# A change to a kernel

A Trainium2 kernel in raw Bass. Each change is traced through the code before it is run; then its result is given, and at the end why.

## The inputs

From the reference program:

~~~python
kernel_name = 'mk_metaformer_d1_conv_nhwc768_r2_ca2980'
~~~

The reference program's inputs, by name, type and shape:

~~~text
x: float32 [1, 48, 48, 384]
L0_conv_qkv_w: float32 [384, 1152]
L0_conv_qkv_b: float32 [1152]
L0_conv_proj_w: float32 [384, 384]
L0_conv_proj_b: float32 [384]
L0_conv_rel_pos_h: float32 [95, 32]
L0_conv_rel_pos_w: float32 [95, 32]
L0_ffn_Wg: float32 [384, 8]
L0_ffn_bg: float32 [8]
L0_ffn_W1: float32 [8, 384, 1536]
L0_ffn_b1: float32 [8, 1536]
L0_ffn_W2: float32 [8, 1536, 384]
L0_ffn_b2: float32 [8, 384]
~~~

## The kernel

This version passes the check below. Parts that the changes do not touch are left out, as marked.

~~~python
from contextlib import ExitStack
import concourse.bass as bass
from concourse import mybir
F32 = mybir.dt.float32
F32R = mybir.dt.float32r
ACT = mybir.ActivationFunctionType
ALU = mybir.AluOpType
AX = mybir.AxisListType
P = 128
SIDE = 48
S = SIDE * SIDE
C = 384
KC = C // P
HEADS = 12
HD = C // HEADS
TILES = S // P
TB = 384
BLOCKS = S // TB
TPB = TB // P
QK_TILES = 2 * KC
HPT = P // HD
REL = 2 * SIDE - 1
VW = 2 * HD + 1
# ... lines 24 to 26 left out
def phase_qkv(nc, x, qkv_w, qkv_b, qkv_b_t, qk_hi_d, qk_lo_d, v_d):
    GT = 6
    LN_STEPS = 7
    with ExitStack() as ctx:
        def sb(name, shape, dt=F32):
            return ctx.enter_context(nc.sbuf_tensor(name, shape, dt))
        def sem(name):
            return ctx.enter_context(nc.semaphore(name))
        x_sb = sb("x_sb", [P, TILES, C])
        xn = [sb(f"xn{i}", [P, TPB, C]) for i in range(2)]
        stats = [sb(f"stats{i}", [P, TPB, 6]) for i in range(2)]
# ... lines 38 to 42 left out
        w_raw = sb("w_raw", [P, KC, 3 * C])
        w_hi = sb("w_hi", [P, KC, 3 * C], F32R)
        w_lo = sb("w_lo", [P, KC, 3 * C], F32R)
# ... lines 46 to 55 left out
        ps_y = ctx.enter_context(nc.psum_tensor("ps_y", [P, 3, 512], F32))
        x_in = [sem(f"x_in{g}") for g in range(TILES // GT)]
        w_in = sem("w_in")
        b_in = sem("b_in")
# ... lines 60 to 62 left out
        w_hi_ok = sem("w_hi_ok")
        w_lo_ok = sem("w_lo_ok")
# ... lines 65 to 73 left out
        y_ok = sem("y_ok")
# ... lines 75 to 78 left out
        block = ctx.enter_context(nc.Block())
# ... lines 80 to 165 left out
            def measured(blk, par):
                for t in range(TPB):
                    last = dve.bn_stats(stats[par][:, t, :], row(blk, t))
                step(last, blk, 1)
                dve.sem_inc(aggr_go, 1)
                for t in range(TPB):
                    last = dve.bn_aggr(mv[par][:, t, :], stats[par][:, t, :])
                step(last, blk, 2)
                dve.tensor_scalar(veps[par][:], mv[par][:, :, 1], LN1_EPS, None, ALU.add).then_inc(ln_step, 1)
# ... lines 175 to 232 left out
        def _(pe):
# ... lines 234 to 271 left out
            projected(BLOCKS - 2, 0)
            projected(BLOCKS - 1, 1, last_block=True)
QB = 2 * TB
QBLOCKS = S // QB
# ... lines 276 to 281 stand in the diff
LOW_LEAD = 2
POOL_EVERY = 3
SHIFT = 12
RING = 4
def one_hots(pool, key_hi, key_rest, hot, done):
    made = 0
    half = SIDE // 2
    column, row, each = [[0, half], [-1, SIDE]], [[-1, half], [0, SIDE]], [[0, half], [0, SIDE]]
    row_mod = [[0, VARIANTS // 2], [-1, VROWS], [0, SIDE]]
    for keys, rows, fills in ((key_hi, P, lambda y: [(-HD, column), (-(HD + SIDE) - y, row)]),
                              (key_rest, TOP, lambda y: [(-2 * HD, column), (-(2 * HD + SIDE), row_mod), (-(TOP - 1), each)])):
# ... lines 293 to 308 left out
def phase_rel(nc, rel_t, qk_hi_d, qk_lo_d, rel_hi_d, rel_lo_d, room, key_hi, key_rest):
    with ExitStack() as ctx:
        def sb(name, shape, dt=F32):
            return ctx.enter_context(nc.sbuf_tensor(name, shape, dt))
        def sem(name):
            return ctx.enter_context(nc.semaphore(name))
# ... lines 315 to 320 left out
        Q_PARTS = 4
# ... lines 322 to 345 left out
        block = ctx.enter_context(nc.Block())
# ... lines 347 to 416 left out
        def _(act):
            act.wait_ge(tab_in, 48)
            act.copy(tab_hi[:], tab_raw[:]).then_inc(tab_hi_ok, 1)
            for g in range(0, GROUPS):
                for f in range(FILLS):
                    a = ORDER[f // (FILLS // 2)]
                    if f % (FILLS // 2) == 0:
                        act.wait_ge(r_out[a], OUTS[a] * (g + 1))
                    act.wait_ge(ps_ok, FILLS * g + f + 2)
                    act.copy(places(out_hi[a], f), results(f % BANKS)).then_inc(r_hi, 1)
        @block.vector
        def _(dve):
            dve.sem_inc(r_lo, BANKS)
            dve.wait_ge(mask_ok, 2)
            dve.wait_ge(tab_hi_ok, 1)
            dve.scalar_tensor_tensor(tab[:], tab_hi[:].bitcast(F32), neg_lo[0:K3, :], tab_raw[:], ALU.mult, ALU.add).then_inc(tab_ok, 1)
            for g in range(0, GROUPS):
                for f in range(FILLS):
                    a = ORDER[f // (FILLS // 2)]
# ... lines 436 to 450 stand in the diff
        p_lo = [sb(f"p_lo{i}", [P, 2, TB], F32R) for i in range(RING)]
        p_both = sb("p_f", [P, 2, 2, TB])
# ... lines 453 to 463 stand in the diff
        ident_ok = sem("ident_ok")
        hi_in = [sem(f"hi_in{i}") for i in range(2)]
        kv_in = [sem(f"kv_in{i}") for i in range(2)]
        rest_in = [sem(f"rest_in{i}") for i in range(QBLOCKS)]
        m_out = sem("m_out")
        hot_ok = sem("hot_ok")
        s_ok = sem("s_ok")
# ... lines 471 to 473 left out
        lo_pool = sem("p_lo_pool")
        pv_ok = sem("pv_ok")
        mm_ok = sem("mm_ok")
        mx_ok = sem("mx_ok")
# ... lines 478 to 480 left out
        acc_a = sem("acc_a")
        acc_d = sem("acc_d")
# ... lines 483 to 491 stand in the diff
            return (par, k + lead) if k + lead < UNITS else (1 - par, k + lead - UNITS)
        def lo_done(h, idx):
            if idx % POOL_EVERY == POOL_EVERY - 1:
                return lo_pool, UNITS // POOL_EVERY * h + idx // POOL_EVERY + 1
# ... lines 496 to 506 left out
        def _(sp):
# ... lines 508 to 530 left out
            def load_max(h, b):
# ... lines 532 to 534 left out
                sp.wait_ge(m_out, 16 * (QBLOCKS * h + b + 1))
                sp.dma_start(query_rest[b][TOP - 1:TOP, :, :].bitcast(F32),
                             row.rearrange("r (a n) -> r a n", a=1).broadcast_to([1, VARIANTS, QB])).then_inc(rest_in[b], 16)
            def store(h, par, b):
                g = (QBLOCKS * par + b) % 2
                sp.wait_ge(acc_a, QBLOCKS * h + b + 2)
                sp.wait_ge(acc_d, QBLOCKS * h + b + 2)
# ... lines 542 to 560 stand in the diff
                load_rest(0, b)
# ... lines 562 to 564 left out
            sp.wait_ge(s_ok, LEAD)
            load_hi(1, 1)
            load_max(0, 2)
# ... lines 568 to 585 stand in the diff
            pool.wait_ge(ident_ok, 1)
            pool.affine_select(out=ident[:], in_=ident[:], compare_op=ALU.not_equal, fill=1.0, base=0,
                               pattern=[[-1, P]], channel_multiplier=1).then_inc(ident_ok, 1)
            one_hots(pool, key_hi[1], key_rest[1], hot, hot_ok)
            def joined(n):
                h, b = n // QBLOCKS, n % QBLOCKS
                g = n % 2
                pool.wait_ge(high_out[g], 16 * (n // 2) + 16)
                pool.dma_start(o_d[h * HD:(h + 1) * HD, b * QB:(b + 1) * QB], o_t[g][HD:2 * HD, :, :].rearrange("r c n -> r (c n)"),
# ... lines 595 to 600 stand in the diff
                        low(pool, UNITS * h + idx, par, idx)
# ... lines 602 to 616 stand in the diff
                tile = slice(s // 3 * P, (s // 3 + 1) * P)
                keys = slice(s % 3 * QB + c * TB, s % 3 * QB + (c + 1) * TB)
                pe.matmul(ps[:, c, 0:TB], query_hi[tp][:, tile], key_hi[tp][:, keys], start=True, stop=True).then_inc(mm_ok, 1)
            def scores(n, par, idx, turn=None):
# ... lines 621 to 631 left out
                last.then_inc(s_ok, 1)
            def pv(h, par, idx):
                j, r = idx % TILES, (2 * par + idx) % RING
                pe.wait_ge(*lo_done(h, idx))
                for part in (p_hi, p_lo):
                    for c in range(2):
# ... lines 638 to 643 stand in the diff
                        pv(h, par, k)
                    up, idx = unit_at(par, k)
                    if not (last and up != par):
# ... lines 647 to 651 left out
                        if turn is not None:
                            pe.wait_ge(neg_ok, QBLOCKS * (h + (turn < 2)) + turn + 1)
# ... lines 654 to 656 left out
                    number = 2 * (UNITS * (h + 1) + k - SHIFT)
                    if maxima:
                        if s == 0:
# ... lines 660 to 673 stand in the diff
                if s >= 3:
                    pe.wait_ge(mx_ok, 2 * (s - 2))
# ... lines 676 to 694 left out
        def _(act):
            def exps(h, par, idx, turn=None):
# ... lines 697 to 701 left out
                if turn is not None:
                    act.copy(neg_mt[turn][:], ps_s[0:6, bank, TB:TB + P]).then_inc(negt_ok, 1)
                if UNITS * h + idx >= 2:
                    act.wait_ge(*(lo_done(h, idx - 2) if idx >= 2 else lo_done(h - 1, idx - 2 + UNITS)))
                act.activation(p_f[idx % 2], ps_s[:, bank:bank + 2, 0:TB], ACT.Exp).then_inc(f_ok, 1)
            def head(h, par, last=False):
                for k in range(UNITS):
                    if k % TILES == TILES - 1:
# ... lines 710 to 719 stand in the diff
            act.sem_inc(acc_a, 1)
            act.sem_inc(f_ok, 2)
            for b in range(2):
                act.wait_ge(turned, b + 1)
                act.copy(neg_mt[b][:], ps_o[0:6, b, 0:P]).then_inc(negt_ok, 1)
# ... lines 725 to 732 left out
        def _(dve):
# ... lines 734 to 737 left out
            def reduce_half(count, s, c):
                dve.wait_ge(mm_ok, 2 * count + c + 1)
                col = s % 3 * 2 + c
                dve.tensor_reduce(mx[s // TILES][:, s // 3 % 6, col:col + 1], ps_m[:, c, 0:TB], AX.X, ALU.max).then_inc(mx_ok, 1)
            def reduce_both(s, ps):
                dve.wait_ge(mm_ok, 2 * s + 2)
# ... lines 744 to 759 stand in the diff
                    if maxima:
                        reduce_half(number, s, 0)
                    up, idx = unit_at(par, k, LOW_LEAD)
                    if not (last and up != par) and idx % POOL_EVERY < POOL_EVERY - 1:
                        low(dve, UNITS * h + k + LOW_LEAD, up, idx)
# ... lines 765 to 770 stand in the diff
                reduce_both(s, [ps_m, ps_s[:, 0:2, :], ps_s[:, 2:4, :]][s % 3])
            for idx in range(LOW_LEAD):
                if idx % POOL_EVERY < POOL_EVERY - 1:
# ... lines 774 to 781 left out
CHUNKS = 3
FCH = FF // CHUNKS
FB = FCH // P
PIECE = KC * FCH
SLOTS = 43
ROWS = SLOTS + 1
PIECES = 2 * CHUNKS
RAWS = 4
MIDDLE = 1.5 * 2.0 ** 30
ROOM_AT = 16512
# ... lines 792 to 797 stand in the diff
    def __init__(self, nc, at, end):
        self.nc, self.at, self.end = nc, at, end
    def __call__(self, name, shape, dt=F32):
        t = self.nc.alloc_sbuf_tensor_at(name, shape, dt, offset=self.at)
        size = 4
        for n in shape[1:]:
            size *= n
        self.at += -(-size // 32) * 32
        assert self.at <= self.end, (name, self.at, self.end)
        return t
def needs(engine, sem, n):
# ... lines 809 to 815 stand in the diff
        self.w1_u, self.b1_t, self.w2_u, self.b2 = w1_u, b1_t, w2_u, b2
        self.out = out[0:S, :]
        self.out_all = out
        self.raw = [sb(f"w_raw{i}_", [P, PIECE]) for i in range(RAWS)]
        self.b1_sb = sb("b1_sb", [P, EXPERTS * FF // P])
# ... lines 821 to 824 left out
        self.at_half = sb("at_half", [1, SLOTS], mybir.dt.int32)
# ... lines 826 to 835 stand in the diff
        self.w_ok = sem("w_ok")
        self.xn_out = [sem(f"xn_out{i}") for i in range(2)]
        self.x1_out = sem("x1_out")
    def load_piece(self, sp, i):
        e, part = i // PIECES, i % PIECES
        src = (self.w1_u, self.w2_u)[part % 2]
        u = e * CHUNKS + part // 2
        sp.dma_start(self.raw[i % RAWS][:], src[u:u + 1, :, :].rearrange("a p n -> (a p) n")).then_inc(self.raw_in[i % RAWS], 16)
    def split_piece(self, engine, i):
        e, part = i // PIECES, i % PIECES
        base = (1 - e % 2) * HALF + part % 2 * (2 * CHUNKS * PIECE) + part // 2 * PIECE
        hi = self.ring[:, base:base + PIECE]
        lo = self.ring[:, base + CHUNKS * PIECE:base + (CHUNKS + 1) * PIECE]
        raw = self.raw[i % RAWS][:]
        engine.wait_ge(self.raw_in[i % RAWS], 16 * (i // RAWS) + 16)
# ... lines 851 to 1007 stand in the diff
            return ctx.enter_context(nc.semaphore(name))
        x1, stats, ident = moe.x1, moe.stats, moe.ident
# ... lines 1010 to 1020 left out
        sb = Place(nc, WORK_AT, FIRST_AT)
# ... lines 1022 to 1030 left out
        before = sb("before", [P, P], F32R)
# ... lines 1032 to 1079 left out
        w_in = sem("g_in")
# ... lines 1081 to 1083 left out
        w_hi_ok = sem("gw_hi_ok")
        w_lo_ok = sem("gw_lo_ok")
        b2_hi_ok = sem("b2_hi_ok")
        b2_lo_ok = sem("b2_lo_ok")
        own = sem("own2")
# ... lines 1089 to 1107 left out
        x1_ok = sem("x1_ok3")
        told_ok = sem("told_ok")
        found_ok = sem("found_ok")
        block = ctx.enter_context(nc.Block())
# ... lines 1112 to 1122 stand in the diff
                sp.dma_start(moe.out.rearrange("(t p) c -> p t c", p=P)[:, tiles, :], x1[:, tiles, :]).then_inc(moe.x1_out, 16)
        @block.gpsimd
        def _(pool):
# ... lines 1126 to 1141 left out
            pool.affine_select(out=before[:], in_=ones_raw[:], compare_op=ALU.is_gt, fill=0.0, base=0,
                               pattern=[[1, P]], channel_multiplier=-1)
            pool.tensor_copy(ones[:], ones_raw[:])
            pool.memset(same_e[:, :, 0:1], 0.0)
            for e in range(1, EXPERTS - 1, 2):
                pool.memset(turn[:, e:e + 1], -1.0)
# ... lines 1148 to 1153 stand in the diff
        @block.tensor
        def _(pe):
# ... lines 1156 to 1262 left out
            def normalised(blk, par):
                for t in range(TPB):
                    tile = bass.ds(TPB * blk + t, 1)
                    last = dve.tensor_scalar(xn[par][:, t, :], x1[:, tile, :].rearrange("p a c -> p (a c)"),
                                             mv[:, tile, 0:1].rearrange("p a c -> p (a c)"), rstd[:, tile],
                                             ALU.subtract, ALU.mult)
                last.then_inc(xn_ok, 1)
# ... lines 1270 to 1369 left out
def phase_experts(nc, xn_d, moe):
    UNITS_F = SLOTS * CHUNKS
    H_RING = 3
    G_RING = 4
    with ExitStack() as ctx:
        def sem(name):
# ... lines 1376 to 1382 stand in the diff
        z_sb = [sb(f"z_sb{i}", [P, FB, P]) for i in range(2)]
        h_f = [sb(f"h_f{i}", [P, FB, P]) for i in range(2)]
# ... lines 1385 to 1389 left out
        ps_o = ctx.enter_context(nc.psum_tensor("ps_o3", [P, 2, 512], F32))
        ps_x = ctx.enter_context(nc.psum_tensor("ps_x", [P, 512], F32))
        x_in = [sem(f"xg_in{i}") for i in range(G_RING)]
# ... lines 1393 to 1401 left out
        y_ok = sem("y_ok4")
        ye_ok = sem("ye_ok")
        sc_out = sem("sc_out")
        block = ctx.enter_context(nc.Block())
        @block.sync
        def _(sp):
            for i in range(PIECES + RAWS, EXPERTS * PIECES):
                sp.wait_ge(moe.w_ok, i - RAWS + 1)
                moe.load_piece(sp, i)
# ... lines 1411 to 1553 left out
        def _(dve):
            for e in range(1, EXPERTS):
                if e == 1:
                    dve.wait_ge(moe.x1_out, 16 * BLOCKS)
                else:
                    end = dve.value_load(moe.ends[0:1, e - 2:e - 1], min_val=1, max_val=CHUNKS * SLOTS)
                for part in range(PIECES):
                    if e > 1:
                        dve.wait_ge(y_ok if part % 2 else z_ok, end + part // 2)
                    moe.split_piece(dve, e * PIECES + part)
def program(nc, x, qkv_w, qkv_b, qkv_b_t, proj_w, proj_b, rel_t, gate_w, gate_b, w1_u, b1_t, w2_u, b2, out):
# ... lines 1565 to 1567 left out
    qk_hi_d = dram("qk_hi_d", [2 * C, S])
    qk_lo_d = dram("qk_lo_d", [2 * C, S])
    v_d = dram("v_d", [HEADS, P, TILES * VW])
    rel_hi_d = dram("rel_hi_d", [HEADS, 2 * SIDE, S])
    rel_lo_d = dram("rel_lo_d", [HEADS, 2 * SIDE, S])
    m_d = dram("m_d", [HEADS, S])
    o_d = dram("o_d", [C, S])
    sums_d = dram("sums_d", [HEADS, S])
    rec_d = dram("rec_d", [HEADS, S])
    xn_d = dram("xn_d", [S, C])
# ... lines 1578 to 1590 stand in the diff
    import numpy as np
# ... lines 1592 to 1616 left out
~~~

## The check

Each version is built for the chip and then run in the instruction-level simulator with its race detector on. The run must end, and the outputs must be finite and agree with the reference within bounds. A version can fail by a data race, a semaphore race, a deadlock, NaN or inf, wrong values, a read of memory that it has not written, or a refusal by the build. The simulator fills memory that was never written with NaN and refuses most reads of bytes that still belong to an earlier tile.

## Change 1, to the kernel above

~~~diff
--- before.py
+++ after.py
@@ -276,6 +276,12 @@
 VARIANTS = TILES // 3
 VROWS = SIDE // VARIANTS
 OALL_HEADS = HEADS - 2
+EARLY = 2 * HPT
+LATE = HEADS - 1 - EARLY
+FIRST_TILE = 26
+SPLITS_AT = [8, 11, 14, 17]
+SCALES_AT = [32, 35, 38, 41, 44, 47]
+LATE_SCALES_AT = [20, 23, 26]
 TOP = 2 * HD + SIDE + VROWS + 1
 UNITS = QBLOCKS * TILES
 LEAD = 3
@@ -436,15 +442,16 @@
                     dve.wait_ge(r_hi, FILLS * g + f + 1)
                     dve.tensor_tensor(places(out_lo[a], f), results(f % BANKS), places(out_hi[a], f).bitcast(F32),
                                       ALU.subtract).then_inc(r_lo, 1)
-def phase_attention(nc, qk_hi_d, qk_lo_d, rel_hi_d, rel_lo_d, v_d, m_d, o_d, sums_d, key_hi0, key_rest0, room):
+def phase_attention(nc, qk_hi_d, qk_lo_d, rel_hi_d, rel_lo_d, v_d, m_d, o_d, sums_d, rec_d,
+                    key_hi0, key_rest0, far, room, x, proj_w, proj_b, x1, stats):
     with ExitStack() as ctx:
         def sb(name, shape, dt=F32):
             return ctx.enter_context(nc.sbuf_tensor(name, shape, dt))
         def sem(name):
             return ctx.enter_context(nc.semaphore(name))
-        query_hi = [sb(f"query_hi{i}", [P, S], F32R) for i in range(2)]
-        key_hi = [key_hi0, sb("key_hi1", [P, S], F32R)]
-        key_rest = [key_rest0, sb("key_rest1", [TOP, S], F32R)]
+        query_hi = [sb("query_hi0", [P, S], F32R), far[2]]
+        key_hi = [key_hi0, far[0]]
+        key_rest = [key_rest0, far[1]]
         query_rest = [sb(f"query_rest{i}", [TOP, VARIANTS, QB], F32R) for i in range(QBLOCKS)]
         val = [sb(f"val{i}", [P, TILES, VW], F32R) for i in range(2)]
         p_hi = [sb(f"p_hi{i}", [P, 2, TB], F32R) for i in range(RING)]
@@ -453,11 +460,25 @@
         p_f = [p_both[:, i, :, :] for i in range(2)]
         hot = p_both[:].rearrange("p i c n -> p (i c n)")[:, 0:S // 2]
         ident = sb("ident2", [P, P])
-        o_all = room[:, 0:KC, :]
         mx = [sb(f"mx{i}", [P, 6, 6]) for i in range(QBLOCKS)]
         neg_m = [sb(f"neg_m{i}", [P, 6]) for i in range(QBLOCKS)]
         neg_mt = [sb(f"neg_mt{i}", [6, P], F32R) for i in range(QBLOCKS)]
-        o_t = [sb(f"o_t{i}", [VW, 2, TB]) for i in range(2)]
+        o_t = [nc.alloc_sbuf_tensor_at(f"o_t{i}", [VW, 2, TB], F32, offset=OT_AT + i * 2 * TB * 4) for i in range(2)]
+        ot_hi, ot_lo = [nc.alloc_sbuf_tensor_at(n, [VW, 2, TB], F32R, offset=OT_AT + i * 2 * TB * 4) for i, n in enumerate(("ot_hi", "ot_lo"))]
+        w_hi = sb("pw_hi", [P, KC, C], F32R)
+        w_lo = sb("pw_lo", [P, KC, C], F32R)
+        own_w_hi = sb("own_w_hi", [VW, C + 2], F32R)
+        own_w_lo = sb("own_w_lo", [VW, C + 2], F32R)
+        flat_early = sb("flat_early", [P, EARLY * S // P])
+        flat_late = sb("flat_late", [P, LATE * S // P])
+        rec = sb("rec", [P, TILES])
+        freed = val[0][:].rearrange("p t w -> p (t w)")
+        part_hi = [freed[:, i * C:(i + 1) * C].rearrange("p (k n) -> p k n", k=KC) for i in range(3)]
+        part_hi.append(sb("part_hi", [P, KC, P], F32R)[:])
+        raw = nc.alloc_sbuf_tensor_at("raw_weights", [P, KC * C + C + 2], F32, offset=ROOM_AT + KC * S * 4)
+        raw_w = raw[:, 0:KC * C].rearrange("p (k n) -> p k n", k=KC)
+        raw_own = raw[0:VW, KC * C:KC * C + C + 2]
+        lows = nc.alloc_sbuf_tensor_at("lows", [P, KC, S], F32R, offset=ROOM_AT)
         ps_s = ctx.enter_context(nc.psum_tensor("ps_s", [P, 4, 512], F32))
         ps_m = ctx.enter_context(nc.psum_tensor("ps_m", [P, 2, 512], F32))
         ps_o = ctx.enter_context(nc.psum_tensor("ps_o", [P, 2, 512], F32))
@@ -483,9 +504,33 @@
         high_out = [sem(f"high_out{i}") for i in range(2)]
         ot_out = [sem(f"ot_out{i}") for i in range(2)]
         low_out = [sem(f"low_out{i}") for i in range(2)]
-        all_in = sem("all_in")
+        raw_zero = sem("raw_zero")
+        raw_in = sem("raw_in")
+        w_split = sem("w_split")
+        sums_in = sem("sums_in")
+        rec_ok = sem("rec_ok")
+        rec_out = sem("rec_out")
+        early_in = sem("early_in")
+        late_in = sem("late_in")
+        spread_in = [sem(f"spread_in{c}") for c in range(KC)]
+        scaled = sem("scaled")
+        x_in = [sem(f"x_in2_{b}") for b in range(QBLOCKS)]
+        part_ok = sem("part_ok")
+        low_ok = sem("low_ok")
+        tail_mm = sem("tail_mm")
+        evicted = sem("evicted")
+        rec_made = sem("rec_made")
         block = ctx.enter_context(nc.Block())
         loop_heads = OALL_HEADS
+        ACC = QBLOCKS * (HEADS - 1) + 1
+        TPQ = TILES // QBLOCKS
+        steps = {}
+        for t in range(TILES):
+            steps.setdefault(FIRST_TILE + 4 * t // 3, []).append(("all", t))
+            steps.setdefault((29 + t if t < TPQ else 37 + t) if t < 2 * TPQ else UNITS, []).append(("own", t))
+        order = [s for k in sorted(steps) for s in sorted(steps[k])]
+        number_of = {s: n for n, s in enumerate(order)}
+        unit_of = {s: k for k in steps for s in steps[k]}
         def chunk_at(h, par, k):
             return (par, UNITS - SHIFT + k) if k < SHIFT else (1 - par, k - SHIFT)
         def unit_at(par, k, lead=LEAD):
@@ -542,19 +587,63 @@
                 sp.dma_start(o_d[bass.ds(h * HD, HD), b * QB:(b + 1) * QB], o_t[g][0:HD, :, :].rearrange("r c n -> r (c n)")).then_inc(high_out[g], 16)
                 sp.dma_start(sums_d[bass.ds(h, 1), b * QB:(b + 1) * QB],
                              o_t[g][VW - 1:VW, :, :].rearrange("r c n -> r (c n)")).then_inc(ot_out[g], 16)
+            def load_weights():
+                sp.wait_ge(raw_zero, 3)
+                sp.dma_start(raw_w[:, 0:KC - 1, :], proj_w[0:(KC - 1) * P, :].rearrange("(k p) n -> p k n", p=P)).then_inc(raw_in, 16)
+                sp.dma_start(raw_w[0:P - HD, KC - 1, :], proj_w[(KC - 1) * P:C - HD, :]).then_inc(raw_in, 16)
+                sp.dma_start(raw_w[P - HD:P - HD + 1, KC - 1, :], proj_b.rearrange("(a n) -> a n", a=1)).then_inc(raw_in, 16)
+                for r in range(2):
+                    sp.dma_start(raw_own[r * HD:(r + 1) * HD, 0:C], proj_w[C - HD:C, :]).then_inc(raw_in, 16)
+            def flat(d, first, heads):
+                return d[first:first + heads, :].rearrange("h n -> (h n)").rearrange("(p n) -> p n", p=P)
+            def joins(n):
+                for g in range(2):
+                    sp.wait_ge(ot_out[g], 16 * ((n + 1 - g) // 2))
+                    sp.wait_ge(low_out[g], 16 * ((n + 1 - g) // 2))
+            def spread(c, slot, heads):
+                for h in range(heads):
+                    row = rec_d[c * HPT + h:c * HPT + h + 1, :].broadcast_to([HD, S])
+                    sp.dma_start(room[h * HD:(h + 1) * HD, slot, :], row).then_inc(spread_in[c], 16)
             def rest(h, par):
                 sp.wait_ge(pv_ok, UNITS * h + RING)
                 load_kv(h + 1, 1 - par)
                 for b in range(QBLOCKS):
                     sp.wait_ge(s_ok, UNITS * h + TILES * (b + 1))
+                    if h == HEADS - 2 and b == 0:
+                        joins(QBLOCKS * EARLY)
+                        sp.dma_start(flat_early[:], flat(sums_d, 0, EARLY)).then_inc(sums_in, 16)
+                        for c in range(2):
+                            sp.dma_start(room[:, c, :], o_d[c * P:(c + 1) * P, :]).then_inc(early_in, 16)
                     load_rest(h + 1, b)
                     store(h, par, b)
+                    if h == HEADS - 2 and b == 0:
+                        sp.wait_ge(rec_ok, 1)
+                        sp.dma_start(flat(rec_d, 0, EARLY), flat_early[:]).then_inc(rec_out, 16)
+                        sp.wait_ge(rec_out, 16)
+                        sp.wait_ge(w_split, 4)
+                        spread(0, 2, HPT)
+                        spread(1, 3, HPT)
                     if b < 2:
                         load_max(h + 1, b)
                 if h < HEADS - 2:
                     sp.wait_ge(s_ok, UNITS * (h + 1) + LEAD)
                     load_hi(h + 2, par)
+                else:
+                    sp.wait_ge(s_ok, UNITS * (h + 1))
+                    for g in range(QBLOCKS):
+                        rows = slice(g * TPQ, (g + 1) * TPQ)
+                        sp.dma_start(x1[:, rows, :], x.rearrange("(t p) c -> p t c", p=P)[:, rows, :]).then_inc(x_in[g], 16)
+                    joins(QBLOCKS * (HEADS - 1))
+                    sp.dma_start(flat_late[:], flat(sums_d, EARLY, LATE)).then_inc(sums_in, 16)
+                    sp.wait_ge(scaled, 6)
+                    sp.dma_start(room[0:P - HD, 2, :], o_d[2 * P:C - HD, :]).then_inc(late_in, 16)
+                    sp.wait_ge(rec_ok, 2)
+                    sp.dma_start(flat(rec_d, EARLY, LATE), flat_late[:]).then_inc(rec_out, 16)
+                    sp.wait_ge(rec_out, 32)
+                    spread(2, 3, LATE)
                 load_max(h + 1, 2)
+                if h == HEADS - 4:
+                    load_weights()
             load_hi(0, 0)
             load_kv(0, 0)
             for b in range(QBLOCKS):
@@ -568,18 +657,6 @@
             for h in range(loop_heads):
                 rest(h, h % 2)
             rest(HEADS - 2, 0)
-            for g in range(2):
-                sp.wait_ge(ot_out[g], 16 * QBLOCKS * OALL_HEADS // 2)
-                sp.wait_ge(low_out[g], 16 * QBLOCKS * OALL_HEADS // 2)
-            for c in range(KC):
-                rows = min(P, OALL_HEADS * HD - c * P)
-                sp.dma_start(o_all[0:rows, c, :], o_d[c * P:c * P + rows, :]).then_inc(all_in, 16)
-            for b in range(QBLOCKS):
-                store(HEADS - 1, 1, b)
-            for g in range(2):
-                sp.wait_ge(ot_out[g], 16 * QBLOCKS * HEADS // 2)
-                sp.wait_ge(low_out[g], 16 * QBLOCKS * HEADS // 2)
-            sp.wait_ge(all_in, 16 * KC)
         @block.gpsimd
         def _(pool):
             pool.memset(ident[:], 0.0).then_inc(ident_ok, 1)
@@ -595,6 +672,46 @@
                                accum_op=ALU.add).then_inc(low_out[g], 16)
             FIRST = 3 * POOL_EVERY
             JOIN = 8
+            pool.memset(raw_w[P - HD:P, KC - 1, :], 0.0).then_inc(raw_zero, 1)
+            pool.memset(raw_own, 0.0).then_inc(raw_zero, 1)
+            pool.wait_ge(raw_zero, 2)
+            pool.memset(raw_own[VW - 1:VW, C:C + 2], 1.0).then_inc(raw_zero, 1)
+            pool.wait_ge(raw_zero, 3)
+            def split_weights(n):
+                pairs = ((w_hi[:], w_lo[:], raw_w), (own_w_hi[:], own_w_lo[:], raw_own))
+                hi, lo, raw = pairs[n // 2]
+                if n == 0:
+                    pool.wait_ge(raw_in, 80)
+                if n % 2 == 0:
+                    pool.tensor_copy(hi, raw).then_inc(w_split, 1)
+                else:
+                    pool.wait_ge(w_split, n)
+                    pool.tensor_tensor(lo, raw, hi.bitcast(F32), ALU.subtract).then_inc(w_split, 1)
+            def scale(n):
+                c, cols = n // QBLOCKS, slice(n % QBLOCKS * QB, (n % QBLOCKS + 1) * QB)
+                rows = P if c < 2 else P - HD
+                if n == 0:
+                    pool.wait_ge(early_in, 32)
+                if c == 2:
+                    pool.wait_ge(late_in, 16)
+                pool.wait_ge(spread_in[c], 16 * (HPT if c < 2 else LATE))
+                pool.tensor_tensor(room[0:rows, c, cols], room[0:rows, c, cols], room[0:rows, (2, 3, 3)[c], cols],
+                                   ALU.mult).then_inc(scaled, 1)
+            def edge():
+                pool.wait_ge(scaled, 6)
+                pool.wait_ge(lo_pool, UNITS // POOL_EVERY * (HEADS - 2) + SCALES_AT[-1] // POOL_EVERY + 2)
+                pool.memset(room[P - HD:P, 2, :], 0.0).then_inc(raw_zero, 1)
+                pool.wait_ge(raw_zero, 4)
+                pool.memset(room[P - HD:P - HD + 1, 2, :], 1.0).then_inc(raw_zero, 1)
+                pool.wait_ge(raw_zero, 5)
+            def high_part(t):
+                if t == 0:
+                    pool.wait_ge(raw_zero, 5)
+                if t % TPQ == 0:
+                    pool.wait_ge(scaled, 7 + t // TPQ)
+                if t >= len(part_hi):
+                    pool.wait_ge(tail_mm, number_of["all", t - len(part_hi)] + 1)
+                pool.tensor_copy(part_hi[t % len(part_hi)], room[:, 0:KC, t * P:(t + 1) * P]).then_inc(part_ok, 1)
             def head(h, par, last=False):
                 for idx in range(FIRST - 1, UNITS + FIRST - 1, POOL_EVERY):
                     if idx < UNITS:
@@ -602,15 +719,27 @@
                     elif not last:
                         low(pool, UNITS * h + idx, 1 - par, idx - UNITS)
                     n = QBLOCKS * h + idx // TILES - 1
-                    if idx % TILES == JOIN and idx < UNITS and n >= 0:
+                    if idx % TILES == JOIN and idx < UNITS and 0 <= n < QBLOCKS * (HEADS - 1):
                         joined(n)
+                    if h == HEADS - 2:
+                        if idx in SPLITS_AT:
+                            split_weights(SPLITS_AT.index(idx))
+                        if idx in SCALES_AT:
+                            scale(SCALES_AT.index(idx))
+                        if idx == SCALES_AT[-1] + POOL_EVERY:
+                            edge()
+                    if last:
+                        if idx in LATE_SCALES_AT:
+                            scale(6 + LATE_SCALES_AT.index(idx))
+                        for t in range(TILES):
+                            if idx <= unit_of["all", t] - 2 < idx + POOL_EVERY:
+                                high_part(t)
             for idx in range(POOL_EVERY - 1, FIRST - 1, POOL_EVERY):
                 low(pool, idx, 0, idx)
             for h in range(loop_heads):
                 head(h, h % 2)
             head(HEADS - 2, 0)
             head(HEADS - 1, 1, last=True)
-            joined(QBLOCKS * HEADS - 1)
         @block.tensor
         def _(pe):
             def half(tp, s, c, ps):
@@ -638,6 +767,24 @@
                         last = pe.matmul(ps_o[0:VW, c, 0:TB], val[par][:, j, :], part[r][:, c, :],
                                          start=(j == 0 and part is p_hi), stop=(j == TILES - 1 and part is p_lo))
                 last.then_inc(pv_ok, 1)
+            def tail(kind, t):
+                n = number_of[kind, t]
+                if n == 0:
+                    pe.wait_ge(mx_ok, 2 * UNITS * HEADS)
+                if n >= 2:
+                    pe.wait_ge(evicted, n - 1)
+                if kind == "all":
+                    pe.wait_ge(low_ok, t + 1)
+                    hi, lo = part_hi[t % len(part_hi)], lows[:, :, t * P:(t + 1) * P]
+                    for m, (v, w) in enumerate([(hi, w_hi), (hi, w_lo), (lo, w_hi)]):
+                        for k in range(KC):
+                            last = pe.matmul(ps_m[:, n % 2, 0:C], v[:, k, :], w[:, k, :], start=(m + k == 0), stop=(m == 2 and k == KC - 1))
+                else:
+                    b, c, cut = t // TPQ, t % TPQ // TPB, slice(t % TPB * P, (t % TPB + 1) * P)
+                    pe.wait_ge(acc_d, ACC + 2 * b + c + 1)
+                    for m, (v, w) in enumerate([(ot_hi, own_w_hi), (ot_hi, own_w_lo), (ot_lo, own_w_hi)]):
+                        last = pe.matmul(ps_m[:, n % 2, 0:C + 2], v[:, c, cut], w[:], start=(m == 0), stop=(m == 2))
+                last.then_inc(tail_mm, 1)
             def head(h, par, last=False):
                 for k in range(UNITS):
                     if k % TILES == TILES - 1:
@@ -660,14 +807,23 @@
                             pe.wait_ge(hi_in[tp], 48 * ((h + 1) // 2 + 1))
                         pe.wait_ge(mx_ok, number - 1)
                         half(tp, s, 0, ps_m)
+                    if last:
+                        for job in order:
+                            if unit_of[job] == k:
+                                tail(*job)
                     if k % TILES == 0:
-                        pe.wait_ge(acc_a, QBLOCKS * h + k // TILES + 1)
-                        pe.wait_ge(acc_d, QBLOCKS * h + k // TILES + 1)
+                        made = QBLOCKS * h + (k // TILES if not last else 2 * (k // TILES)) + 1
+                        pe.wait_ge(acc_a, made)
+                        pe.wait_ge(acc_d, made)
                     if k % TILES < TILES - 1:
                         pv(h, par, k)
                     if maxima:
                         pe.wait_ge(mx_ok, number)
                         half(tp, s, 1, ps_m)
+                if last:
+                    for job in order:
+                        if unit_of[job] == UNITS:
+                            tail(*job)
             pe.wait_ge(hi_in[0], 48)
             spare = [ps_m, ps_s[:, 0:2, :], ps_s[:, 2:4, :]]
             for s in range(UNITS - SHIFT):
@@ -710,10 +866,20 @@
                         b = k // TILES
                         g = (QBLOCKS * par + b) % 2
                         act.wait_ge(pv_ok, UNITS * h + k + 1 + RING)
-                        if QBLOCKS * h + b >= 2:
-                            act.wait_ge(ot_out[g], 16 * ((QBLOCKS * h + b) // 2))
-                            act.wait_ge(low_out[g], 16 * ((QBLOCKS * h + b) // 2))
-                        act.copy(o_t[g][:, 0, :], ps_o[0:VW, 0, 0:TB]).then_inc(acc_a, 1)
+                        if last:
+                            if b == 0:
+                                for i in range(2):
+                                    act.wait_ge(ot_out[i], 16 * ((QBLOCKS * h + 1 - i) // 2))
+                                    act.wait_ge(low_out[i], 16 * ((QBLOCKS * h + 1 - i) // 2))
+                            else:
+                                act.wait_ge(tail_mm, number_of["own", TPQ * b - 1] + 1)
+                            for c in range(2):
+                                act.copy(ot_hi[:, c, :], ps_o[0:VW, c, 0:TB]).then_inc(acc_a, 1)
+                        else:
+                            if QBLOCKS * h + b >= 2:
+                                act.wait_ge(ot_out[g], 16 * ((QBLOCKS * h + b) // 2))
+                                act.wait_ge(low_out[g], 16 * ((QBLOCKS * h + b) // 2))
+                            act.copy(o_t[g][:, 0, :], ps_o[0:VW, 0, 0:TB]).then_inc(acc_a, 1)
                     up, idx = unit_at(par, k)
                     if not (last and up != par):
                         exps(h + (up != par), up, idx, turned_at(k, last))
@@ -744,16 +910,50 @@
                 col = s % 3 * 2
                 dve.tensor_reduce(mx[s // TILES][:, s // 3 % 6, col:col + 2], ps[:, :, 0:TB], AX.X, ALU.max).then_inc(mx_ok, 2)
                 negated(s, s)
+            def low_part(t):
+                dve.wait_ge(part_ok, t + 1)
+                piece = room[:, 0:KC, t * P:(t + 1) * P]
+                dve.tensor_tensor(lows[:, :, t * P:(t + 1) * P], piece, part_hi[t % len(part_hi)].bitcast(F32), ALU.subtract).then_inc(low_ok, 1)
+            def added(kind, t):
+                n = number_of[kind, t]
+                if kind == "all":
+                    if t % TPQ == 0:
+                        dve.wait_ge(x_in[t // TPQ], 16)
+                    dve.wait_ge(tail_mm, n + 1)
+                    dve.tensor_tensor(x1[:, t, :], ps_m[:, n % 2, 0:C], x1[:, t, :], ALU.add).then_inc(evicted, 1)
+                else:
+                    dve.wait_ge(tail_mm, n + 1)
+                    dve.reciprocal(rec[:, t:t + 1], ps_m[:, n % 2, C:C + 1]).then_inc(rec_made, 1)
+                    dve.wait_ge(evicted, n)
+                    dve.wait_ge(rec_made, t + 1)
+                    dve.scalar_tensor_tensor(x1[:, t, :], ps_m[:, n % 2, 0:C], rec[:, t:t + 1], x1[:, t, :], ALU.mult, ALU.add).then_inc(evicted, 1)
+                    if t > 0:
+                        measured(t - 1)
+            def measured(t):
+                dve.wait_ge(evicted, number_of["own", t] + 1)
+                dve.bn_stats(stats[:, t, :], x1[:, t, :])
             def head(h, par, last=False):
                 for k in range(UNITS):
                     if k % TILES == TILES - 1:
                         b = k // TILES
                         g = (QBLOCKS * par + b) % 2
                         dve.wait_ge(pv_ok, UNITS * h + k + 1 + RING)
-                        if QBLOCKS * h + b >= 2:
-                            dve.wait_ge(ot_out[g], 16 * ((QBLOCKS * h + b) // 2))
-                            dve.wait_ge(low_out[g], 16 * ((QBLOCKS * h + b) // 2))
-                        dve.tensor_copy(o_t[g][:, 1, :], ps_o[0:VW, 1, 0:TB]).then_inc(acc_d, 1)
+                        if last:
+                            for c in range(2):
+                                dve.wait_ge(acc_a, ACC + 2 * b + c + 1)
+                                dve.tensor_tensor(ot_lo[:, c, :], ps_o[0:VW, c, 0:TB], ot_hi[:, c, :].bitcast(F32),
+                                                  ALU.subtract).then_inc(acc_d, 1)
+                        else:
+                            if QBLOCKS * h + b >= 2:
+                                dve.wait_ge(ot_out[g], 16 * ((QBLOCKS * h + b) // 2))
+                                dve.wait_ge(low_out[g], 16 * ((QBLOCKS * h + b) // 2))
+                            dve.tensor_copy(o_t[g][:, 1, :], ps_o[0:VW, 1, 0:TB]).then_inc(acc_d, 1)
+                    if h == HEADS - 2 and k == TILES + 4:
+                        dve.wait_ge(sums_in, 16)
+                        dve.reciprocal(flat_early[:], flat_early[:]).then_inc(rec_ok, 1)
+                    if last and k == 12:
+                        dve.wait_ge(sums_in, 32)
+                        dve.reciprocal(flat_late[:], flat_late[:]).then_inc(rec_ok, 1)
                     tp, s = chunk_at(h, par, k)
                     maxima = not (last and tp != par)
                     number = UNITS * (h + 1) + k - SHIFT
@@ -765,6 +965,18 @@
                     if maxima:
                         reduce_half(number, s, 1)
                         negated(number, s)
+                    if last:
+                        for job in order:
+                            if unit_of[job] == k + 2 and job[0] == "all":
+                                low_part(job[1])
+                        for job in order:
+                            if unit_of[job] == k - 1:
+                                added(*job)
+                if last:
+                    for job in order:
+                        if unit_of[job] >= UNITS - 1:
+                            added(*job)
+                    measured(TILES - 1)
             dve.sem_inc(acc_d, 1)
             dve.sem_inc(pv_ok, RING)
             for s in range(UNITS - SHIFT):
@@ -792,6 +1004,8 @@
 PERSIST_AT = ROOM_AT + HPT * S * 4
 RING_AT = 81888
 HALF = 4 * CHUNKS * PIECE
+STATS_AT = RING_AT - 448
+OT_AT = 229344 - 2 * 2 * TB * 4
 WORK_AT = RING_AT + TILES * C * 4
 FIRST_AT = RING_AT + HALF * 4
 class Place:
@@ -809,7 +1023,7 @@
     if n > 0:
         engine.wait_ge(sem, n)
 class Sparse:
-    def __init__(self, nc, ctx, w1_u, b1_t, w2_u, b2, out):
+    def __init__(self, nc, ctx, w1_u, b1_t, w2_u, b2, out, x1, stats):
         def sem(name):
             return ctx.enter_context(nc.semaphore(name))
         sb = Place(nc, PERSIST_AT, RING_AT)
@@ -826,10 +1040,10 @@
         self.at_piece = sb("at_piece", [1, SLOTS], mybir.dt.int32)
         self.at_bias = sb("at_bias", [1, SLOTS], mybir.dt.int32)
         self.ends = sb("ends", [1, EXPERTS], mybir.dt.int32)
-        self.stats_at = sb.at
-        self.stats = sb("x1_stats", [P, TILES, 6])
+        self.free_at = sb.at
+        self.stats = stats
         self.ring = nc.alloc_sbuf_tensor_at("w_ring", [P, 2 * HALF], F32R, offset=RING_AT)
-        self.x1 = nc.alloc_sbuf_tensor_at("x1", [P, TILES, C], F32, offset=RING_AT)
+        self.x1 = x1
         self.b_in = sem("b_in3")
         self.raw_in = [sem(f"raw_in{i}") for i in range(RAWS)]
         self.split_hi = sem("split_hi")
@@ -851,157 +1065,6 @@
         engine.tensor_copy(hi, raw).then_inc(self.split_hi, 1)
         engine.wait_ge(self.split_hi, i + 1)
         engine.tensor_tensor(lo, raw, hi.bitcast(F32), ALU.subtract).then_inc(self.w_ok, 1)
-def phase_proj(nc, x, o_d, sums_d, rec_d, proj_w, proj_b, room, moe):
-    with ExitStack() as ctx:
-        def sem(name):
-            return ctx.enter_context(nc.semaphore(name))
-        FLAT = HEADS * S // P
-        o_all = room[:, 0:KC, :]
-        rsum = room[0:HEADS, KC, :]
-        x1, stats = moe.x1, moe.stats
-        sb = Place(nc, WORK_AT, FIRST_AT)
-        rflat = sb("rflat", [P, FLAT])
-        spread = sb("spread", [HEADS, KC, P])
-        o_f = [sb(f"o_f{i}", [P, KC, TB]) for i in range(2)]
-        o_hi = [sb(f"o_hi{i}", [P, KC, TB], F32R) for i in range(2)]
-        o_lo = [sb(f"o_lo{i}", [P, KC, TB], F32R) for i in range(2)]
-        w_raw = sb("pw_raw", [P, KC, C])
-        w_hi = sb("pw_hi", [P, KC, C], F32R)
-        w_lo = sb("pw_lo", [P, KC, C], F32R)
-        p_b = sb("p_b", [P, C])
-        ps_r = ctx.enter_context(nc.psum_tensor("ps_r", [P, KC, 512], F32))
-        ps_y = ctx.enter_context(nc.psum_tensor("ps_y2", [P, TPB, 512], F32))
-        s_in = sem("sums_in")
-        rec_out = sem("rec_out")
-        rec_in = sem("rec_in")
-        o_in = sem("o_in")
-        X_LOADS = BLOCKS // 2
-        x_in = [sem(f"x_in2_{g}") for g in range(X_LOADS)]
-        w_in = sem("w_in2")
-        spread_made = sem("spread_made")
-        w_hi_ok = sem("w_hi_ok2")
-        w_lo_ok = sem("w_lo_ok2")
-        x_ok = sem("x_ok")
-        r_ok = sem("r_ok")
-        spread_ok = sem("spread_ok")
-        of_ok = sem("of_ok")
-        ohi_ok = sem("ohi_ok")
-        olo_ok = sem("olo_ok")
-        y_ok = sem("y_ok2")
-        x1_ok = sem("x1_ok")
-        block = ctx.enter_context(nc.Block())
-        @block.sync
-        def _(sp):
-            sp.dma_start(rflat[:], sums_d.rearrange("h n -> (h n)").rearrange("(p n) -> p n", p=P)).then_inc(s_in, 16)
-            rows = OALL_HEADS * HD - (KC - 1) * P
-            sp.dma_start(o_all[rows:P, KC - 1, :], o_d[OALL_HEADS * HD:C, :]).then_inc(o_in, 16)
-            sp.wait_ge(r_ok, 1)
-            sp.dma_start(rec_d.rearrange("h n -> (h n)").rearrange("(p n) -> p n", p=P), rflat[:]).then_inc(rec_out, 16)
-            sp.wait_ge(rec_out, 16)
-            sp.dma_start(rsum, rec_d).then_inc(rec_in, 16)
-            for g in range(X_LOADS):
-                rows = slice(g * TILES // X_LOADS, (g + 1) * TILES // X_LOADS)
-                sp.dma_start(x1[:, rows, :], x.rearrange("(t p) c -> p t c", p=P)[:, rows, :]).then_inc(x_in[g], 16)
-            for i in range(RAWS):
-                moe.load_piece(sp, i)
-            sp.dma_start(moe.b1_sb[:], moe.b1_t).then_inc(moe.b_in, 16)
-            for i in range(RAWS, PIECES):
-                sp.wait_ge(moe.w_ok, i - RAWS + 1)
-                moe.load_piece(sp, i)
-            sp.wait_ge(moe.b_in, 16)
-        @block.gpsimd
-        def _(pool):
-            pool.memset(spread[:], 1.0).then_inc(spread_made, 1)
-            flat = spread[:].rearrange("h c r -> h (c r)")
-            pool.wait_ge(spread_made, 1)
-            pool.affine_select(out=flat, in_=flat, compare_op=ALU.is_ge, fill=0.0, base=0,
-                               pattern=[[1, KC * P]], channel_multiplier=-HD).then_inc(spread_made, 1)
-            pool.wait_ge(spread_made, 2)
-            pool.affine_select(out=flat, in_=flat, compare_op=ALU.is_ge, fill=0.0, base=HD - 1,
-                               pattern=[[-1, KC * P]], channel_multiplier=HD).then_inc(spread_made, 1)
-            pool.wait_ge(w_in, 32)
-            bias = p_b[:].rearrange("p (a n) -> p a n", a=1).broadcast_to([P, TPB, C])
-            for b in range(BLOCKS):
-                rows = x1[:, b * TPB:(b + 1) * TPB, :]
-                pool.wait_ge(x_in[b * X_LOADS // BLOCKS], 16)
-                pool.tensor_tensor(rows, rows, bias, ALU.add).then_inc(x_ok, 1)
-            for i in range(PIECES):
-                moe.split_piece(pool, i)
-        @block.tensor
-        def _(pe):
-            def spread_block(blk):
-                pe.wait_ge(of_ok, blk + 1)
-                for c in range(KC):
-                    last = pe.matmul(ps_r[:, c, 0:TB], spread[:, c, :], rsum[:, bass.ds(blk * TB, TB)],
-                                     start=True, stop=True)
-                last.then_inc(spread_ok, 1)
-            def product(blk, par):
-                pe.wait_ge(olo_ok, blk + 1)
-                for t in range(TPB):
-                    pe.wait_ge(x1_ok, TPB * blk + t + 1)
-                    cut = slice(t * P, (t + 1) * P)
-                    for n, (v, w) in enumerate([(o_hi, w_hi), (o_hi, w_lo), (o_lo, w_hi)]):
-                        for k in range(KC):
-                            last = pe.matmul(ps_y[:, t, 0:C], v[par][:, k, cut], w[:, k, :],
-                                             start=(n + k == 0), stop=(n == 2 and k == KC - 1))
-                    last.then_inc(y_ok, 1)
-            pe.wait_ge(spread_made, 3)
-            pe.wait_ge(rec_in, 16)
-            pe.wait_ge(w_lo_ok, 1)
-            spread_block(0)
-            for i in range(0, BLOCKS // 2 - 1):
-                for par in range(2):
-                    spread_block(2 * i + par + 1)
-                    product(2 * i + par, par)
-            spread_block(BLOCKS - 1)
-            product(BLOCKS - 2, 0)
-            product(BLOCKS - 1, 1)
-        @block.scalar
-        def _(act):
-            act.dma_start(w_raw[:], proj_w.rearrange("(k p) n -> p k n", p=P)).then_inc(w_in, 16)
-            act.dma_start(p_b[:], proj_b.rearrange("(a n) -> a n", a=1).broadcast_to([P, C])).then_inc(w_in, 16)
-            act.wait_ge(w_in, 32)
-            act.copy(w_hi[:], w_raw[:]).then_inc(w_hi_ok, 1)
-            for i in range(0, BLOCKS // 2):
-                for par in range(2):
-                    blk = 2 * i + par
-                    act.wait_ge(of_ok, blk + 2)
-                    act.copy(o_hi[par][:], o_f[par][:]).then_inc(ohi_ok, 1)
-        @block.vector
-        def _(dve):
-            def normalised(blk, par):
-                dve.wait_ge(spread_ok, blk + 1)
-                dve.tensor_tensor(o_f[par][:], ps_r[:, :, 0:TB], o_all[:, :, bass.ds(blk * TB, TB)], ALU.mult).then_inc(of_ok, 1)
-                dve.wait_ge(ohi_ok, blk + 1)
-                dve.tensor_tensor(o_lo[par][:], o_f[par][:], o_hi[par][:].bitcast(F32), ALU.subtract).then_inc(olo_ok, 1)
-            def added(blk):
-                dve.wait_ge(x_ok, blk + 1)
-                for t in range(TPB):
-                    dve.wait_ge(y_ok, TPB * blk + t + 1)
-                    row = x1[:, bass.ds(TPB * blk + t, 1), :].rearrange("p a c -> p (a c)")
-                    dve.tensor_tensor(row, ps_y[:, t, 0:C], row, ALU.add).then_inc(x1_ok, 1)
-            def measured(blk):
-                dve.wait_ge(x1_ok, TPB * blk + 2 * TPB)
-                for t in range(TPB):
-                    tile = bass.ds(TPB * blk + t, 1)
-                    dve.bn_stats(stats[:, tile, :].rearrange("p a c -> p (a c)"), x1[:, tile, :].rearrange("p a c -> p (a c)"))
-            dve.sem_inc(x1_ok, TPB)
-            dve.sem_inc(of_ok, 1)
-            dve.wait_ge(s_in, 16)
-            dve.reciprocal(rflat[:], rflat[:]).then_inc(r_ok, 1)
-            dve.wait_ge(w_hi_ok, 1)
-            dve.tensor_tensor(w_lo[:], w_raw[:], w_hi[:].bitcast(F32), ALU.subtract).then_inc(w_lo_ok, 1)
-            dve.wait_ge(o_in, 16)
-            normalised(0, 0)
-            for i in range(0, BLOCKS // 2 - 1):
-                for par in range(2):
-                    normalised(2 * i + par + 1, 1 - par)
-                    added(2 * i + par)
-                    measured(2 * i + par)
-            normalised(BLOCKS - 1, 1)
-            for blk in (BLOCKS - 2, BLOCKS - 1):
-                added(blk)
-                measured(blk)
 def phase_gates(nc, gate_w, gate_b, xn_d, moe):
     with ExitStack() as ctx:
         def sem(name):
@@ -1112,11 +1175,19 @@
         @block.sync
         def _(sp):
             sp.dma_start(b2_raw[:], moe.b2).then_inc(b2_in, 16)
-            for i in range(PIECES, PIECES + RAWS):
+            for i in range(RAWS):
                 moe.load_piece(sp, i)
+            sp.dma_start(moe.b1_sb[:], moe.b1_t).then_inc(moe.b_in, 16)
             for blk in range(BLOCKS):
+                if 2 <= blk and RAWS + blk - 2 < PIECES:
+                    sp.wait_ge(moe.w_ok, blk - 1)
+                    moe.load_piece(sp, RAWS + blk - 2)
                 sp.wait_ge(xn_ok, blk + 1)
                 sp.dma_start(xn_d.rearrange("(t p) c -> p t c", p=P)[:, blk * TPB:(blk + 1) * TPB, :], xn[blk % 2][:]).then_inc(moe.xn_out[blk % 2], 16)
+            for i in range(PIECES, PIECES + RAWS):
+                sp.wait_ge(moe.w_ok, i - RAWS + 1)
+                moe.load_piece(sp, i)
+            sp.wait_ge(moe.b_in, 16)
             for blk in range(BLOCKS):
                 tiles = slice(blk * TPB, (blk + 1) * TPB)
                 sp.wait_ge(x1_ok, TPB * (blk + 1))
@@ -1148,6 +1219,8 @@
             pool.memset(many[:, 0:1], -1.0).then_inc(const_ok, 1)
             pool.wait_ge(b2_hi_ok, 1)
             pool.tensor_tensor(b2_lo[:], b2_raw[:], b2_hi[:].bitcast(F32), ALU.subtract).then_inc(b2_lo_ok, 1)
+            for i in range(PIECES):
+                moe.split_piece(pool, i)
             for t in range(TILES):
                 pool.wait_ge(bt_ok, t + 1)
                 pool.tensor_tensor(x1[:, t, :], x1[:, t, :], bt[t % 2][:], ALU.add).then_inc(x1_ok, 1)
@@ -1376,7 +1449,7 @@
             return ctx.enter_context(nc.semaphore(name))
         sb = Place(nc, ROOM_AT, PERSIST_AT)
         x_g = [sb(f"x_g{i}", [P, C]) for i in range(G_RING - 1)]
-        x_g.append(Place(nc, moe.stats_at, RING_AT)("x_g_last", [P, C]))
+        x_g.append(Place(nc, moe.free_at, RING_AT)("x_g_last", [P, C]))
         xt_hi = [sb(f"xg_hi{i}", [P, KC, P], F32R) for i in range(2)]
         xt_lo = [sb(f"xg_lo{i}", [P, KC, P], F32R) for i in range(2)]
         xt_f = sb("xg_f", [P, KC, P])
@@ -1578,13 +1651,19 @@
     phase_qkv(nc, x, qkv_w, qkv_b, qkv_b_t, qk_hi_d, qk_lo_d, v_d)
     with ExitStack() as ctx:
         room = ctx.enter_context(nc.sbuf_tensor("room", [P, HPT, S], F32))
+        x1 = nc.alloc_sbuf_tensor_at("x1", [P, TILES, C], F32, offset=RING_AT)
+        stats = nc.alloc_sbuf_tensor_at("x1_stats", [P, TILES, 6], F32, offset=STATS_AT)
         with ExitStack() as keys:
+            far = [keys.enter_context(nc.sbuf_tensor("key_hi1", [P, S], F32R)),
+                   keys.enter_context(nc.sbuf_tensor("key_rest1", [TOP, S], F32R)),
+                   keys.enter_context(nc.sbuf_tensor("query_hi1", [P, S], F32R))]
+            keys.enter_context(nc.sbuf_tensor("margin", [P, (RING_AT - PERSIST_AT) // 4 - 3 * S], F32))
             key_hi = keys.enter_context(nc.sbuf_tensor("key_hi0", [P, S], F32R))
             key_rest = keys.enter_context(nc.sbuf_tensor("key_rest0", [TOP, S], F32R))
             phase_rel(nc, rel_t, qk_hi_d, qk_lo_d, rel_hi_d, rel_lo_d, room, key_hi, key_rest)
-            phase_attention(nc, qk_hi_d, qk_lo_d, rel_hi_d, rel_lo_d, v_d, m_d, o_d, sums_d, key_hi, key_rest, room)
-        moe = Sparse(nc, ctx, w1_u, b1_t, w2_u, b2, out)
-        phase_proj(nc, x, o_d, sums_d, rec_d, proj_w, proj_b, room, moe)
+            phase_attention(nc, qk_hi_d, qk_lo_d, rel_hi_d, rel_lo_d, v_d, m_d, o_d, sums_d, rec_d,
+                            key_hi, key_rest, far, room, x, proj_w, proj_b, x1, stats)
+        moe = Sparse(nc, ctx, w1_u, b1_t, w2_u, b2, out, x1, stats)
         phase_gates(nc, gate_w, gate_b, xn_d, moe)
         phase_experts(nc, xn_d, moe)
 def kernel(**inputs):
~~~

### Trace

1. The hunks in order.
 - Constants: EARLY = 8, LATE = 3, FIRST_TILE, the pool schedules.
 - Attention buffers: key/query slot 1 become `far`; `o_t` fixed at OT_AT; `ot_hi`/`ot_lo`, `raw`, `lows`, weights, `flat_*`, `part_hi` are new.
 - Semaphores and the `steps`/`order` tables.
 - sync: `load_weights`, `joins`, `spread`, longer `rest`; the final stores go.
 - gpsimd: memsets, `split_weights`, `scale`, `edge`, `high_part`.
 - tensor: `tail` into `ps_m`, new `acc_a`/`acc_d` counts.
 - scalar and vector: last-head split of `ps_o`, `low_part`, `added`, `measured`.
 - `phase_proj` is deleted; its expert piece loads and splits move to `phase_gates`.
 - `x_g_last` at `free_at`; `program` allocates x1, stats, far, margin.

2. Addresses. PERSIST_AT = 16512 + 36864 = 53376. `far` is 3 × 9216, to 81024; `margin` is 7128 − 6912 = 216 floats, to 81888 = RING_AT. Stats sit at 81440 for 432 bytes, inside margin. key_hi0 and key_rest0 end at 100320, `query_hi0` at 109536. x1 is 27648 bytes from 81888, so it ends at 109536 and covers exactly those three.

3. Does attention fit below OT_AT = 229344 − 6144 = 223200? From 109536: query_rest 55296 → 164832; val 2 × 4704 → 174240; p_hi and p_lo 24576 → 198816; p_both 6144 → 204960; ident 512, mx 480, neg_m 96, neg_mt 1536 → 207584; pw 9216 → 216800; own_w 3136 → 219936; flats 800 → 220736; rec 96 → 220832; part_hi 1536 → 222368. It fits with 832 bytes spare. The inner sizes of `phase_rel` are left out.

4. Can the x load strike live keys? It follows `sp.wait_ge(s_ok, UNITS * (h + 1))` at h = 10, i.e. 594: all scores of head 10. Head 11 and its maxima use index 1. The Trainium skill states that matmuls complete in program order, so earlier reads of slot 0 have ended.

5. Weights. `raw` is 1538 floats in room slot 3 (2304). The memsets cover rows 96–127 of chunk 2 and all 65 rows of `raw_own`; `raw_zero` reaches 3 before the DMAs. Five DMAs give 80, matching `wait_ge(raw_in, 80)`. Row 96 holds the bias, rows 97–127 zero; `raw_own[64, C:C+2]` is 1, so column C of an own product is the softmax sum. Every byte that the split reads is written. `spread(1, 3)` overwrites slot 3 only after `w_split` 4.

6. Early heads. `joins(24)` waits 12 blocks on each parity. Slots 0 and 1 load heads 0–7; the reciprocal on vector at k = 22 follows `sums_in` 16; `rec_out` 16 precedes the spread that reads `rec_d`. Could `scale(0)` at pool idx 32 block the chain? Vector's k = 22 needs pool low units up to about 23, already issued; `joined(30)` at idx 26 needs `store(10,0,0)`, which stands before `rec_ok` on sync. No cycle.

7. Late heads. `joins(33)` wants 17 and 16. `joined(32)` runs at head 11 idx 8 and waits only for a store already issued. Vector at k = 12 waits `sums_in` 32, which hangs on that join alone. Slots 2 and 3 are reused after `scaled` 6. `edge` writes rows 96–127 of slot 2, disjoint from the load of rows 0–95; its `lo_pool` value is 180 + 15 + 2 = 197, just the increment from idx 50 (180 + 16 + 1). `load_max(11, 2)` comes later than before, but is first needed around unit 36, after idx 20.

8. `high_part`: unit 26 for t = 0 gives idx 23, after `scale` at 20 (scaled 7); t = 6 at idx 32 needs 8; t = 17 has unit 48 and idx 44, needing 9. Is val[0] free for `part_hi`? 1152 of 1170 floats are used; the chain through `joins(33)` implies block 32 was copied out after head 10's last pv. Slot reuse for t ≥ 4 waits for the tail of t − 4, and that tail waited for `low_ok`, so vector's read is covered too.

9. `lows` aliases room slots 0–2, so `low_part` subtracts in place. Pool's read of the tile precedes it through `part_ok`; each output element has its own input's address, and the tensor engine reads the F32R name that vector wrote.

10. `tail` and `ps_m`. Maxima end at k = 11 with mx_ok = 2 × 648 = 1296, the value job 0 waits for. Order begins all0, all1, all2, own0 (29), all3 (30), own1 (30). Job n waits `evicted` n − 1, meaning job n − 2 left bank n % 2. For own1, n = 5: own0 is evicted in vector's k = 30. Units of "all" are distinct, so n − 2 never lies in the same unit before the end. Outputs of 384 and 386 columns stay in one bank.

11. Deadlock at pool: at idx, the stall for t − 4 needs PE at k' ≤ idx − 1 (unit of t minus 5 or 6). PE there needs low units at most idx − 1, which pool has issued; vector's k' needs tiles of unit k' + 2, earlier than t. It closes.

12. Block ends in head 11. Initial 1 plus 33 gives 34; two increments each for `acc_a` and `acc_d` make 36, what PE waits for at k = 18 (33 + 2 + 1). Own t = 0 waits 35, right. Is `ot_hi`/`ot_lo` over `o_t` safe? Scalar at b = 0 waits both parities at 17 and 16, and vector follows `acc_a`. At b = 1 (k = 35) scalar waits for own 5, unit 34. Its evictions need own4 in vector's k = 34, before vector's k = 35. At PE k = 35, all7 needs all6 evicted, after vector's block-end wait on pv 35; that pv is issued at the head of the iteration. Scalar on bank c + 1 and vector on bank c do not collide.

13. `added`: each "all" precedes its "own" (t = 5: 32, 34; t = 11: 40, 48; t ≥ 12: 54). `wait_ge(evicted, n)` covers the same-engine read-after-write, and `rec_made` covers the scalar operand. Only one operand is in PSUM. Jobs of unit 53 and above are drained after the loop, and `measured(17)` closes the stats.

14. Gates. Pieces 4 and 5 load at blk 2 and 3 with w_ok 1 and 2; pieces 6–9 wait 3–6, supplied by pool's six splits into the ring's second half (FIRST_AT), clear of x1. Could sync's blk 2 wait close a loop? Pool splits after `wait_ge(b2_hi_ok, 1)`; whose instruction raises that is left out. If it followed the normalised blocks there would be a hang, but its input `b2_in` is the first DMA issued. Nothing printed closes a loop.

15. `free_at`: `x_g_last` of 1536 bytes already fitted from that point to RING_AT, so `free_at` ≤ 80352, below stats at 81440; gates may read stats.

16. No fault is found. The riskiest new access is pool's write of `part_hi` over val[0], closed by `pool.wait_ge(spread_in[c], ...)` behind `joins(QBLOCKS * (HEADS - 1))`. The residual risk lies in left-out gate lines and fixed-address allocation. Forecast: the version passes.

Verdict before the run: it passes the check (chance of passing: 77 in 100).

### Result

The version passed the check. It also gave the right result on a Trainium2 chip.

## Why change 1 passed

A near version deadlocked:

~~~text
DeadlockException: Deadlock detected!
simulate(): machine quiescent with 12 timeline(s) still parked — deadlock:
  Core 0: ACT waits for PE, PE waits for DVE, DVE waits for ACT.
  Core 0: ACT is stuck at I-16563 (TensorCopy, kernel.py:877): tail_mm (Sem190) is 8 and must be >= 18. PE I-12873 (Matmult, kernel.py:781) would add 1, but comes 9 instructions after I-12864, where PE is stuck; 27 more instructions would add to it.
  Core 0: PE is stuck at I-12864 (EventSemaphore, just before kernel.py:781): evicted (Sem191) is 6 and must be >= 7. DVE I-20252 (TensorTensor, kernel.py:923) would add 1, but comes 4 instructions after I-20245, where DVE is stuck; 29 more instructions would add to it.
[cut]
~~~

From that version to this one:

~~~diff
--- before.py
+++ after.py
@@ -528,5 +528,5 @@
         for t in range(TILES):
             steps.setdefault(FIRST_TILE + 4 * t // 3, []).append(("all", t))
-            steps.setdefault((36 + t if t < TPQ else 37 + t) if t < 2 * TPQ else UNITS, []).append(("own", t))
+            steps.setdefault((29 + t if t < TPQ else 37 + t) if t < 2 * TPQ else UNITS, []).append(("own", t))
         order = [s for k in sorted(steps) for s in sorted(steps[k])]
         number_of = {s: n for n, s in enumerate(order)}
~~~

The easiest break was the second block end of the last head. At k = 35 scalar refills `ot_hi` only after `act.wait_ge(tail_mm, number_of["own", TPQ * b - 1] + 1)`, so own 5 must be reachable by tensor before that block end. The line that ensures it is `(29 + t if t < TPQ else 37 + t)`: own 0 to own 5 fall in units 29 to 34. Own 5 is job 12; it needs 11 evictions, the last being own 4 (unit 33), done in vector's k = 34, before vector's block end.

The near version's `36 + t` put own 5 in unit 41 as job 17. Scalar then waited for 18, as the message says, with `tail_mm` at 8. Job 8 (all 8, unit 36) needed `evicted` 7; job 6 (all 6, unit 34) is evicted only at the end of vector's k = 35. Vector was already in that block end, likely at `dve.wait_ge(acc_a, ACC + 2 * b + c + 1)` with value 37; the message shows only that it waits for ACT.

The rule comes from code and message: each engine runs its own stream in order, so a wait cannot depend on work that sits behind it in the loop.

The trace in hindsight. The forecast was right. Step 12 decided it: scalar at k = 35 waits for own 5 in unit 34, whose evictions end with own 4 in vector's k = 34; the near version's message confirms that this is the dangerous place. Step 16 instead ranks the `part_hi` write as riskiest, though its closing line holds.

Recounted: 222368 against OT_AT 223200, `raw_in` 80, `lo_pool` 197, 1296 for `mx_ok`, 36 for `acc_a`, job 5 for own 1.

Step 14 rested on a left-out line, the increment of `b2_hi_ok`, and step 3 left the inner sizes of `phase_rel` open. The pass settles both: it builds and no hang follows. The run on the chip also gave the right result.

To carry over. When work is interleaved into a loop by a table of unit numbers, check for each buffer refill that the last reader's unit, and the evictions that reader needs, come before the refill's iteration on every engine in the chain.
